# A change to a kernel

A Trainium2 kernel in raw Bass. Each change is traced through the code before it is run; then its result is given, and at the end why.

## The inputs

From the reference program:

~~~python
kernel_name = 'mk_conv_preact_d2_conv_nchw256_38b39b'
~~~

The reference program's inputs, by name, type and shape:

~~~text
x: float32 [8, 256, 64, 64]
L0_conv_w_qkv: float32 [768, 256]
L0_conv_w_kg: float32 [36, 192]
L0_conv_b_kg: float32 [36]
L0_conv_alpha: float32 []
L0_conv_beta: float32 []
L0_conv_w_proj: float32 [256, 256]
L1_conv_w_off: float32 [27, 256, 3, 3]
L1_conv_b_off: float32 [27]
L1_conv_w: float32 [256, 256, 3, 3]
~~~

## The kernel

This version passes the check below. Parts that the changes do not touch are left out, as marked.

~~~python
from contextlib import ExitStack
import concourse.bass as bass
from concourse import mybir
F32 = mybir.dt.float32
U32 = mybir.dt.uint32
I32 = mybir.dt.int32
BF16 = mybir.dt.bfloat16
ALU = mybir.AluOpType
ACT = mybir.ActivationFunctionType
AX = mybir.AxisListType
P = 128
C = 256
H = W = 64
L = H * W
CH = 512
NCH = L // CH
RO = 8
EW = W + 2
EH = H + 1
NE = EW * EH
NX = 8
NG = 10
NV = 6
NBANK = 6
NE_BUF = 8
NVT = 13
UNITS = NCH * 9
PAIRS = 2 * UNITS
LEAD = 30
LEAST = 4
BURST = 3
FIRST = 4
PROJ = 2
ADD = 2
LAST = 8
HOP = 3
NFIRST, NCONST = 9, 8
NST, ST = 6, 4
WEIGHT = {"st1": 5, "n.aggr": 2, "n.mean": 1, "n.dev": 4, "n.var": 1, "n.root": 1, "n.fin": 2,
          "qkv": 6, "s": 5, "ext": 6, "lt": 3, "soft.max": 5, "soft.mix": 9, "soft.turn": 3, "sel": 5, "pv": 8,
          "proj": 7, "proj.end": 8, "tp": 7, "om": 7, "ot": 4, "w.pos": 5, "w.mix": 11}
class Rotation:
    def __init__(self, n):
        self.idle = [(k, None) for k in range(n)]
        self.place, self.before, self.turn, self.fills = {}, {}, {}, {}
        self.count, self.filled = [0] * n, [0] * n
    def take(self, use):
        k, before = self.idle.pop(0)
        self.count[k] += 1
        self.filled[k] += use[0] != "lg"
        self.place[use], self.before[use] = k, before
        self.turn[use], self.fills[use] = self.count[k], self.filled[k]
    def give(self, use):
        self.idle.append((self.place[use], use))
def alternate(*streams):
    streams = list(streams)
    while streams:
        for g in list(streams):
            step = next(g, "end")
            if step == "end":
                streams.remove(g)
            else:
                yield step
def order_of_steps(NB):
    IDLE = ("idle",)
    have_kv, have_x1 = set(), set()
    offsets_run = [False]
    def hop(n):
        for _ in range(n):
            yield IDLE
    def norm(j, b):
        if j == 1:
            yield ("n.aggr", j, b)
            yield from hop(HOP)
        for kind in ("n.mean", "n.dev", "n.var", "n.root", "n.fin"):
            yield (kind, j, b)
            yield from hop(HOP)
    def stats1(b):
        for c in range(NCH):
            yield ("st1", b, c)
            if b > 0 and NCH * b + c + NST < NCH * NB:
                yield ("st1.load", *divmod(NCH * b + c + NST, NCH))
        yield ("st1.aggr", b)
    def qkv(b, c):
        yield ("xn", b, c)
        for n in range(8):
            yield ("qkv", b, c, n)
        have_kv.add((b, c))
        yield ("qkv.end", b, c)
    def scores(b, c):
        for bank in range(2):
            while bank == 1 and c + 1 < NCH and (b, c + 1) not in have_kv:
                yield IDLE
            for hp in range(2):
                yield ("s", b, c, bank, hp)
            yield IDLE
            yield ("ext", b, c, bank)
        yield ("lg.out", b, c)
        yield ("lt", b, c)
    def mix(b, c):
        alone = HOP if c == NCH - 1 else 0
        for kind in ("soft.max", "soft.exp", "soft.mix", "soft.turn", "soft.out"):
            yield (kind, b, c)
            yield from hop(alone)
        while c > 0 and (b, c - 1) not in have_x1:
            yield IDLE
        for hp in range(2):
            for bank in range(2):
                yield ("sel", b, c, bank, hp)
            yield from hop(1 + alone)
            yield ("pv", b, c, hp)
    def project(b, c):
        for _ in range(PROJ):
            yield IDLE
        for oh in range(2):
            yield ("proj", b, c, oh)
            for _ in range(ADD - 1):
                yield IDLE
        have_x1.add((b, c))
        yield ("proj.end", b, c)
    def first_scores(b):
        for _ in range(FIRST):
            yield IDLE
        yield from alternate(scores(b, 0), qkv(b, 1))
    def begin():
        for c in range(NCH):
            yield ("load_x", 0, c)
        yield from stats1(0)
        yield ("fold",)
        yield ("setup",)
        yield from norm(0, 0)
        yield ("load_late",)
        for n in range(NST):
            yield ("st1.load", 1, n)
        yield from qkv(0, 0)
        yield from first_scores(0)
    def layer0(b):
        for c in range(NCH):
            if b > 0 and c + 3 < NCH:
                yield ("load_x", b, c + 3)
            now = [mix(b, c)]
            if c + 2 < NCH:
                now.append(qkv(b, c + 2))
            if c + 1 < NCH:
                now.append(scores(b, c + 1))
            if c > 0:
                now.append(project(b, c - 1))
            if b == 0 and c + 1 < NB:
                now.append(stats1(c + 1))
            yield from alternate(*now)
        if b == 0:
            yield from alternate(hop(LAST), norm(0, 1))
        else:
            yield from hop(LAST)
        yield from project(b, NCH - 1)
        yield from norm(1, b)
        yield IDLE
    def offsets(b, c):
        if c + 1 < NCH:
            yield ("pd", b, c + 1)
        yield ("tp", b, c)
        for jj in range(3):
            yield ("om", b, c, jj)
        yield ("om.out", b, c)
        if b + 1 < NB and 1 <= c <= 3:
            yield ("load_x", b + 1, c - 1)
    def weights(b, c):
        yield ("ot", b, c)
        yield ("w.pos", b, c)
        yield ("w.exp", b, c)
        yield ("w.mix", b, c)
    def offset_phase(b):
        before = iter(())
        yield ("pd", b, 0)
        yield from hop(HOP)
        for c in range(NCH):
            beside = [qkv(b + 1, 0)] if c == NCH - 2 and b + 1 < NB else []
            yield from alternate(offsets(b, c), before, *beside)
            before = weights(b, c)
        yield from alternate(before, first_scores(b + 1) if b + 1 < NB else iter(()))
    def front(b):
        offsets_run[0] = False
        yield from layer0(b)
        offsets_run[0] = True
        yield from offset_phase(b)
        offsets_run[0] = False
    steps = list(begin())
    n = len(steps)
    steps += list(front(0))
    weigh = lambda s: max(WEIGHT.get(s[0], 0), LEAST)
    total = sum(weigh(s) for s in steps[n:] if s[0][:3] != "st1")
    for b in range(NB):
        fr = front(b + 1) if b + 1 < NB else iter(())
        done = 0
        def fill(n, done):
            step = 0
            while done < LEAD + n * total // (4 * UNITS) and step < BURST * total // (4 * UNITS):
                s = next(fr, None)
                if s is None:
                    break
                steps.append(s)
                step += weigh(s)
                done += weigh(s)
            return done
        def scale(m):
            if m < PAIRS:
                steps.append(("scale", b, m, not offsets_run[0]))
        steps.append(("gather", b, 0, NG))
        scale(0)
        scale(1)
        done = fill(0, done)
        for m in range(PAIRS):
            steps.append(("lerp", b, m))
            done = fill(2 * m + 1, done)
            steps.append(("turn", b, m - 1))
            if m > 0:
                steps.append(("gather", b, 2 * (m - 1) + NG, 2 * m + NG))
            scale(m + 2)
            done = fill(2 * m + 2, done)
        steps.append(("turn", b, PAIRS - 1))
        steps.append(("conv.end", b))
        steps.extend(fr)
    return steps
def rotations(steps):
    banks, prods = Rotation(NBANK), Rotation(NE_BUF)
    for s in steps:
        kind = s[0]
        b = s[2] if kind[:2] == "n." else s[1] if len(s) > 1 else 0
        g = b * NCH + s[2] if len(s) > 2 and kind[:2] != "n." else 0
        if kind in ("n.mean", "n.var"):
# ... lines 231 to 244 left out
        elif kind in ("s", "sel"):
# ... lines 246 to 273 left out
            if s[3] == 1:
                banks.give(("pj", g, 0))
            banks.take(("pj", g, s[3]))
        elif kind == "proj.end":
            banks.give(("pj", g, 1))
        elif kind == "tp":
            for i in range(3):
                banks.take(("tp", g, i))
        elif kind == "om":
            if s[3] == 0:
                for i in range(3):
                    banks.give(("tp", g, i))
                    prods.take(("tt", g, i))
                banks.take(("om", g))
        elif kind == "om.out":
            banks.give(("om", g))
            for i in range(3):
                prods.give(("tt", g, i))
        elif kind == "ot":
            banks.take(("ot", g))
        elif kind == "w.pos":
            banks.give(("ot", g))
        elif kind == "turn":
            if s[2] >= 0:
# ... lines 298 to 300 left out
TILES = (((1, 1, 5, 0), (2, 3, 7, 4)), ((-1, 0, 1, 0), (0, 0, 3, 1), (3, 5, 8, 4), (4, 7, 8, 7)))
OWN, BORDER = 0, 1
PLACES = ((1, 4, 1), (0, 4, 3))
ROWS = (((2, 2, 1), (1, 2, 3)), ((0, 6, 1), (0, 5, 2)))
def columns(ap, four, r):
    first, outer, inner = four
    return bass.AP(ap.tensor, ap.offset + W * first + r, [ap.ap[0], (W * outer, 2), (W * inner, 2), (3, (W + 2 - r) // 3)])
def runs(g):
    slot = 4 * g % NVT
    n = min(4, NVT - slot)
    return [(0, slot, n)] + ([(n, 0, 4 - n)] if n < 4 else [])
def scale_counts(steps):
    out, n = {}, {True: 0, False: 0}
    for s in steps:
        if s[0] == "scale":
            for i in range(2):
                n[s[3]] += 1
                out[2 * (s[1] * PAIRS + s[2]) + i] = (s[3], n[s[3]])
    return out
def build(nc, x, wqk, wv, wn, wkx, bkg, alpha, beta, wproj, woff, boff, wconv,
          ident, g8, selx, selp, band, selo, base, out):
    NB = x.shape[0]
    steps = order_of_steps(NB)
    banks, prods = rotations(steps)
    scaled = scale_counts(steps)
    ctx = ExitStack()
    with ctx:
        def sb(name, shape, dt=F32):
            return ctx.enter_context(nc.sbuf_tensor(name, shape, dt))
        def sem(name):
            return ctx.enter_context(nc.semaphore(name))
# ... lines 332 to 336 left out
        s_ident = sb("s_ident", [P, P])
# ... lines 338 to 349 left out
        X = [sb(f"X{i}", [P, 2, CH]) for i in range(NX)]
        R = sb("R", [P, 2, CH])
        XN = sb("XN", [P, 2, CH])
        KP = [sb(f"KP{i}", [P, 2, RO + 2, EW]) for i in range(3)]
        VP = sb("VP", [P, NVT, C + 36])
        QB = [sb(f"QB{i}", [P, 2, CH]) for i in range(2)]
        CB = sb("CB", [P, 16, 32], BF16)
        G = [sb(f"G{i}", [P, 1024]) for i in range(NG)]
        V = [sb(f"V{i}", [P, C]) for i in range(NV)]
        VT = [sb(f"VT{i}", [P, 2, CH]) for i in range(2)]
        IDX = [sb(f"IDX{i}", [P, 32 * 9], U32) for i in range(2)]
        WT = [sb(f"WT{i}", [P, 32 * 9, 4]) for i in range(2)]
        st1 = sb("st1", [P, 2, 8, 6])
# ... lines 363 to 368 left out
        gn2 = [sb(f"gn2_{i}", [P, 3, 2]) for i in range(2)]
        E = [sb(f"E{i}", [P, CH]) for i in range(NE_BUF)]
        ACX = sb("ACX", [P, 5 * C])
        AC = ACX[:, 0:2 * CH].rearrange("p (h n) -> p h n", h=2)
        LS = sb("LS", [P, CH])
        CT = ACX[:, 4 * C:5 * C].bitcast(BF16)
        sm = sb("sm", [P, 3, 16])
        SC = sb("SC", [P, 432])
        sd, se, sk = SC[:, 0:144], SC[:, 144:288], SC[:, 288:432]
        OM = LS
# ... lines 379 to 381 left out
        ps = [ctx.enter_context(nc.psum_tensor(f"ps{i}", [P, CH], F32)) for i in range(8)]
        CV = ps[0:2]
        BK = ps[2:8]
        WN = [G[1][:, :].rearrange("p (m i) -> p m i", i=C), G[2][:, 0:2 * C].rearrange("p (m i) -> p m i", i=C)]
        WK = G[3][:, 0:216].rearrange("p (m k) -> p m k", k=36)
        X1 = [nc.dram_tensor(f"x1_{i}", [P, 2, W * H], F32, kind="Internal").ap() for i in range(2)]
        T = [nc.dram_tensor(f"table{i}", [NE, 512], F32, kind="Internal").ap() for i in range(2)]
        d_first, d_const = sem("d_first"), sem("d_const")
        d_woff, d_wconv = sem("d_woff"), sem("d_wconv")
        d_zero = sem("d_zero")
# ... lines 392 to 394 left out
        d_t = [sem(f"d_t{i}") for i in range(NE_BUF)]
# ... lines 396 to 401 left out
        folded = sem("folded")
        conv = sem("conv")
        xn_done = sem("xn_done")
        root = sem("root")
        soft_exp = sem("soft_exp")
        fill = sem("fill")
        mask_exp = sem("mask_exp")
        act_scale = sem("act_scale")
        kv_zero = sem("kv_zero")
        setup = sem("setup")
        st1_done = sem("st1_done")
        aggr = [sem(f"aggr{j}") for j in range(2)]
        st2_done = sem("st2_done")
        nrm = sem("nrm")
        soft = sem("soft")
        kernel_done = sem("kernel_done")
        edge = sem("edge")
# ... lines 419 to 423 left out
        SOFT, WTS, NRM = 9, 19, 5
        def filled(use):
            return full[banks.place[use]], banks.fills[use]
        def freed(use):
            return free[banks.place[use]], banks.turn[use]
        def need_bank(e, use):
            if banks.turn[use] > 1:
                e.wait_ge(free[banks.place[use]], banks.turn[use] - 1)
        def need_prod(e, use):
            before = prods.before[use]
            if before is None:
                return
            if before[0] == "s":
                e.wait_ge(logit, 2 * before[1] + before[2] + 1)
            elif before[0] == "sel":
                e.wait_ge(*filled(("pv", before[1], before[3] // 2)))
            else:
                need_rows(e, prods.place[use], before[1])
        def kernels_by(g):
            return sum(3 * len(runs(n)) for n in range(g + 1))
        def kv_view(g):
            return KP[g % 3]
        def k_view(g):
            return KP[g % 3][:, :, :, :].rearrange("p h r w -> p h (r w)")[:, :, 0:CH]
        def chunk_of(t, c):
            return t.rearrange("(h p) n -> p h n", p=P)[:, :, c * CH:(c + 1) * CH]
        def need_kv_slot(e, b, c):
            g = b * NCH + c
            if c >= 3:
                e.wait_ge(*filled(("s", g - 2, 1, 3)))
            elif b > 0:
                e.wait_ge(*filled(("om", g - 3)))
            else:
                e.wait_ge(kv_zero, 3)
        def need_pd_slot(e, b, c):
            g = b * NCH + c
            if c >= 3:
                e.wait_ge(*filled(("om", g - 3)))
            else:
                e.wait_ge(*filled(("s", b * NCH + NCH - 1, 1, 3)))
        def edges_by(b, c):
            return 5 * b + (2, 3, 4, 4, 4, 4, 4, 5)[c]
        def need_rows(e, k, g):
            n = sum(v == k and key[0] == "tt" and key[1] <= g for key, v in prods.place.items())
            if n > 0:
                e.wait_ge(d_t[k], 32 * n)
        def norm_parts(j, b):
            if j == 1:
                return 2 + b, mv, gnt, gn2[b % 2]
            part = slice(0, 2) if b == 0 else slice(2, 2 * NB)
            return b, mv1[:, part, :], gnt1[:, :, part], gn1[:, :, part]
        def stat_place(b, c):
            n = NCH * (b - 1) + c
            return n % NST, n // NST
        def unit(u):
            return divmod(u, 9)
        block = ctx.enter_context(nc.Block())
        @block.sync
        def _(e):
            for c in range(NCH):
                e.dma_start(X[c][:, :, :], chunk_of(x[0, :, :], c)).then_inc(d_x[c], 16)
            for dst, src in ((s_g8[:, :], g8),
# ... lines 486 to 488 left out
                             (s_wv[:, :, 0:C], wv.rearrange("(h p) o -> p h o", p=P))):
                e.dma_start(dst, src).then_inc(d_first, 16)
            e.dma_start(row[0:1, 0:36], bkg).then_inc(d_first, 16)
            e.dma_start(row[0:1, 36:63], boff).then_inc(d_first, 16)
            e.dma_start(row[0:1, 63:64], alpha).then_inc(d_first, 16)
            e.dma_start(row[0:1, 64:65], beta).then_inc(d_first, 16)
            for dst, src in ((s_wqk[:, :, :], wqk.rearrange("(h p) o -> p h o", p=P)),
                             (s_ident[:, :], ident), (s_selx[:, :, :], selx), (s_band[:, :, :], band.bitcast(BF16)),
                             (s_selp[:, :, :], selp.bitcast(BF16)),
                             (s_wproj[:, :, :], wproj.rearrange("(h p) o -> p h o", p=P)),
                             (s_selo[:, :], selo), (s_base[:, :, :], base)):
                e.dma_start(dst, src).then_inc(d_const, 16)
            e.wait_ge(setup, 1)
            for i in range(2):
                e.dma_start(T[i][0:EW, 0:C], G[0][0:EW, 0:C]).then_inc(d_zero, 16)
                e.dma_start(T[i][(EH - 1) * EW:EH * EW, C:2 * C], G[0][0:EW, 0:C]).then_inc(d_zero, 16)
            for s in steps:
                kind = s[0]
                if kind == "load_late":
                    e.dma_start(s_woff[:, :, :, :], woff.rearrange("(h p) t o -> p h t o", p=P)).then_inc(d_woff, 16)
                    e.dma_start(s_wconv[:, :, :, :], wconv.rearrange("(h p) t o -> p h t o", p=P)).then_inc(d_wconv, 16)
                elif kind == "st1.load":
# ... lines 511 to 515 left out
                elif kind == "load_x" and s[1] > 0:
                    b, c = s[1:]
                    e.wait_ge(fill, (b - 1) * NCH + min(c + 2, NCH))
                    e.wait_ge(d_s[c], 16 * b)
                    e.dma_start(X[c][:, :, :], chunk_of(x[b, :, :], c)).then_inc(d_x[c], 16)
                elif kind == "proj.end":
                    b, c = s[1:]
                    e.wait_ge(*freed(("pj", b * NCH + c, 1)))
                    if b > 1:
                        e.wait_ge(d_r, 16 * ((b - 2) * NCH + c + 1))
                    e.dma_start(X1[b % 2][:, :, c * CH:(c + 1) * CH], X[c][:, :, :]).then_inc(d_s[c], 16)
                elif kind == "om.out":
                    b, c = s[1:]
                    g = b * NCH + c
                    if b > 1:
                        e.wait_ge(lerp[2], 2 * PAIRS * (b - 1))
                    for i in range(3):
                        e.wait_ge(*freed(("tp", g, i)))
                        k = prods.place["tt", g, i]
                        for half in range(2):
                            pos = (RO * c + 1 - half) * EW + 176 * i
                            dst = T[b % 2][pos:pos + 176, half * C:(half + 1) * C].rearrange("(a p) c -> p a c", p=88)
                            e.dma_start(dst, E[k][0:88, :].rearrange("p (a c) -> p a c", c=C)).then_inc(d_t[k], 16)
                elif kind in ("turn", "conv.end"):
                    b, m = s[1], s[2] if kind == "turn" else PAIRS
                    u, pair = divmod(m, 2)
                    c, t = unit(u)
                    if kind == "conv.end" or (t == 1 and pair == 1 and u > 8):
                        done = b * NCH + (c - 1 if kind == "turn" else NCH - 1)
                        e.wait_ge(resid, 2 * (done + 1))
                        e.dma_start(chunk_of(out[b, :, :], done % NCH), R[:, :, :]).then_inc(d_o, 16)
                    if kind == "turn" and t == 4 and pair == 0:
                        g = b * NCH + c
# ... lines 549 to 551 left out
                        e.dma_start(R[:, :, :], X1[b % 2][:, :, c * CH:(c + 1) * CH]).then_inc(d_r, 16)
            e.wait_ge(d_o, 16 * NB * NCH)
        @block.gpsimd
        def _(e):
# ... lines 556 to 559 left out
            for s in steps:
                kind = s[0]
                if kind == "gather":
                    b, lo, hi = s[1:]
                    for n in range(lo, min(hi, 2 * PAIRS)):
                        u, i = divmod(n, 4)
                        c, t = unit(u)
                        a = 2 * PAIRS * b + n
                        col = (4 * c + i) * 9 + t
                        if n == 0:
                            e.wait_ge(d_zero, 64)
                            e.wait_ge(st1_done, 16 * NB)
                            for k in range(NE_BUF):
                                need_rows(e, k, NCH * (b + 1) - 1)
                        if n % 36 == 0:
                            e.wait_ge(wts, WTS * (b * NCH + c + 1))
                        if a >= NG:
# ... lines 577 to 581 left out
        def _(e):
            e.wait_ge(d_first, 16 * NFIRST)
            def contract(oh, b, u):
                c, t = unit(u)
                g = b * NCH + c
                U = b * UNITS + u
# ... lines 588 to 593 left out
                for h in range(2):
                    mm = e.matmul(CV[oh][:, :], s_wconv[:, h, t, oh * P:(oh + 1) * P], VT[U % 2][:, h, :],
                                  start=(t == 0 and h == 0), stop=(t == 8 and h == 1))
                mm.then_inc(conv, 1)
            for s in steps:
                kind = s[0]
                if kind in ("n.mean", "n.var"):
# ... lines 601 to 604 left out
                    if kind == "n.mean":
                        e.wait_ge(aggr[j], 2 * (b + 1) if j == 1 or b == 0 else 2 * NB)
                    else:
                        e.wait_ge(nrm, NRM * k + 3)
                    src = stat[:, :, 0] if kind == "n.mean" else tmp[:, 2, :]
                    e.matmul(BK[banks.place[use]][:, 0:dst.shape[2]], s_g8[:, :], src, start=True, stop=True).then_inc(filled(use)[0], 1)
                elif kind == "fold":
                    for h in range(2):
                        for m in range(6):
                            mm = e.matmul(BK[banks.place["fold", 0]][:, 36 * h:36 * h + 36], WN[m // 4][:, m % 4, h * P:(h + 1) * P],
                                          WK[:, m, :], start=(m == 0), stop=(m == 5))
                    mm.then_inc(filled(("fold", 0))[0], 1)
                elif kind == "qkv":
                    b, c, n = s[1:]
# ... lines 619 to 629 left out
                    for h in range(2):
# ... lines 631 to 633 left out
                        else:
                            mm = e.matmul(bank[:, 0:C + 36], XN[:, h, (n - 4) * P:(n - 3) * P], s_wv[:, h, :],
                                          start=(h == 0), stop=(h == 1))
                    mm.then_inc(filled(use)[0], 1)
                elif kind == "s":
                    b, c, bank, hp = s[1:]
# ... lines 640 to 648 left out
                    for v in tiles:
                        t, lo, hi, at = v
                        for h in heads:
# ... lines 652 to 656 left out
                            if v is tiles[-1]:
                                mm.then_inc(filled(use)[0], 1)
                elif kind == "ext":
                    b, c, bank = s[1:]
# ... lines 661 to 667 left out
                    for of in (OWN, BORDER):
                        for r in range(3):
                            for h in range(4):
                                mm = e.matmul(columns(BK[banks.place["lg", g]][32 * h:32 * h + 32, :], ROWS[bank][of], r),
                                              s_selx[:, 2 * r + of, :],
                                              columns(E[prods.place["s", g, bank, h]][:, :], PLACES[of], r),
                                              start=False, stop=(bank == 1 and of == BORDER and r == 2))
                    mm.then_inc(logit, 1)
                elif kind == "lt":
                    g = s[1] * NCH + s[2]
# ... lines 678 to 680 left out
                    for i in range(4):
                        mm = e.transpose(BK[banks.place[use]][:, P * i:P * i + P], LS[:, P * i:P * i + P], s_ident[:, :])
                    mm.then_inc(filled(use)[0], 1)
                elif kind == "soft.turn":
                    g = s[1] * NCH + s[2]
                    use = ("cb", g)
                    if g == 0:
                        e.wait_ge(setup, 2)
                    e.wait_ge(soft, SOFT * (g + 1))
                    need_bank(e, use)
                    cbb = BK[banks.place[use]][:, :].bitcast(BF16)
                    for i in range(4):
                        mm = e.transpose(cbb[:, P * i:P * i + P], CB[:, 4 * i:4 * i + 4, :].rearrange("p h k -> p (h k)"), s_idb[:, :])
                    mm.then_inc(filled(use)[0], 1)
                elif kind == "sel":
                    b, c, bank, hp = s[1:]
# ... lines 697 to 702 left out
                    for of in (OWN, BORDER):
                        for r in range(3):
                            for h in heads:
# ... lines 706 to 709 left out
                                if of == BORDER and r == 2:
                                    mm.then_inc(filled(use)[0], 1)
                elif kind == "pv":
                    b, c, hp = s[1:]
# ... lines 714 to 719 left out
                    for t, lo, hi in ((0, 0, 3), (2, 3, 7), (4, 7, 8), (-1, 0, 1), (1, 1, 5), (3, 5, 8)) if c + 1 < NCH else (
# ... lines 721 to 725 left out
                        for h in (2 * hp, 2 * hp + 1):
                            mm = e.matmul(BK[banks.place[use]][64 * (h % 2):64 * (h % 2) + 64, W * lo:W * hi],
                                          VP[:, (4 * g + t) % NVT, 64 * h:64 * h + 64],
                                          E[prods.place["sel", g, bank, h]][:, W * at:W * (at + hi - lo)],
                                          start=(t == 0), stop=(t == 3 and lo == 5))
                    mm.then_inc(filled(use)[0], 1)
                elif kind == "proj":
                    b, c, oh = s[1:]
# ... lines 734 to 738 left out
                    for h in range(2):
                        mm = e.matmul(BK[banks.place[use]][:, :], s_wproj[:, h, oh * P:(oh + 1) * P], AC[:, h, :],
                                      start=(h == 0), stop=(h == 1))
                    mm.then_inc(filled(use)[0], 1)
                elif kind == "tp":
                    b, c = s[1:]
                    g = b * NCH + c
                    e.wait_ge(fill, g + 1)
                    e.wait_ge(edge, edges_by(b, c))
                    flat = kv_view(g)[:, :, :, :].rearrange("p h r w -> p h (r w)")
                    for i in range(3):
                        use = ("tp", g, i)
                        need_bank(e, use)
                        for a in range(2):
                            for h in range(2):
                                pos = EW + 88 * (2 * i + a)
                                mm = e.transpose(BK[banks.place[use]][0:88, (2 * a + h) * P:(2 * a + h + 1) * P],
                                                 flat[:, h, pos:pos + 88], s_ident[:, :])
                        mm.then_inc(filled(use)[0], 1)
                elif kind == "om":
                    b, c, jj = s[1:]
                    g = b * NCH + c
                    use = ("om", g)
                    if jj == 0:
                        need_bank(e, use)
                        if g == 0:
                            e.wait_ge(d_woff, 16)
                    for n in range(8 * jj, min(8 * jj + 8, 16)):
                        tap, h = divmod(n, 2)
                        ky, kx = divmod(tap, 3)
                        q = n % 4
# ... lines 770 to 777 left out
                    if jj == 2:
                        mm.then_inc(filled(use)[0], 1)
                elif kind == "ot":
                    g = s[1] * NCH + s[2]
                    use = ("ot", g)
                    e.wait_ge(*freed(("om", g)))
                    need_bank(e, use)
                    for i in range(4):
                        mm = e.matmul(BK[banks.place[use]][:, 27 * i:27 * i + 27], OM[:, P * i:P * i + P], s_selo[:, :],
                                      start=True, stop=True)
                    mm.then_inc(filled(use)[0], 1)
                elif kind == "turn" and s[2] >= 0:
                    b, m = s[1:]
                    u, pair = divmod(m, 2)
                    M = b * PAIRS + m
# ... lines 793 to 799 left out
                    for n in range(2):
                        for h in range(2):
                            mm = e.transpose(BK[banks.place[use]][:, 2 * P * h + P * n:2 * P * h + P * n + P],
                                             V[(2 * M + n) % NV][:, h * P:(h + 1) * P], s_ident[:, :])
                    mm.then_inc(filled(use)[0], 1)
                elif kind == "conv.end":
                    b = s[1]
# ... lines 807 to 810 left out
        def _(e):
            def evacuate(g, n):
                use = ("qkv", g, n)
                src = BK[banks.place[use]]
                e.wait_ge(*filled(use))
                if n < 2:
                    if n == 0 and g > 1:
                        e.wait_ge(*filled(("s", g - 2, 1, 3)))
                    dst, view = QB[g % 2][:, n, :], src[:, :]
                elif n < 4:
                    if n == 2:
                        need_kv_slot(e, *divmod(g, NCH))
                    dst, view = k_view(g)[:, n % 2, :], src[:, :]
                else:
                    if n == 4 and g > 2:
                        e.wait_ge(*filled(("pv", g - 3, 1)))
                    dst, view = VP[:, (4 * g + n - 4) % NVT, :], src[:, 0:C + 36]
                e.activation(dst, view, ACT.Copy).then_inc(freed(use)[0], 1)
            for s in steps:
                kind = s[0]
# ... lines 831 to 835 left out
                elif kind == "xn":
# ... lines 837 to 839 left out
                    if c == 0:
                        e.wait_ge(nrm, NRM * (1 if b == 0 else 2))
                    if g > 0:
                        e.wait_ge(*filled(("qkv", g - 1, 7)))
# ... lines 844 to 851 left out
                elif kind == "lg.out":
# ... lines 853 to 857 left out
                    elif g > 0:
                        e.wait_ge(*filled(("ot", g - 1)))
                    e.activation(LS[:, :], BK[banks.place[use]][:, :], ACT.Copy).then_inc(freed(use)[0], 1)
                elif kind == "soft.exp":
                    g = s[1] * NCH + s[2]
                    e.wait_ge(*freed(("lt", g)))
                    e.activation(se[:, :], sd[:, :], ACT.Exp).then_inc(soft_exp, 1)
                elif kind == "soft.out":
# ... lines 866 to 869 left out
                    if g > 0:
                        e.wait_ge(*filled(("sel", g - 1, 1, 3)))
                    e.activation(CT[:, :], BK[banks.place[use]][:, :].bitcast(BF16)[:, 0:CH], ACT.Copy).then_inc(freed(use)[0], 1)
                elif kind == "pv":
                    b, c, hp = s[1:]
# ... lines 875 to 877 left out
                    if g > 0 and hp == 0:
                        e.wait_ge(*filled(("pj", g - 1, 1)))
                    e.activation(AC[:, hp, :], BK[banks.place[use]][:, :], ACT.Copy).then_inc(freed(use)[0], 1)
                elif kind == "pd":
                    b, c = s[1:]
                    g = b * NCH + c
                    gn = gn2[b % 2]
                    PD = kv_view(g)
                    if c == 0:
                        e.wait_ge(nrm, NRM * (3 + b))
                    need_pd_slot(e, b, c)
                    for h in range(2):
# ... lines 890 to 893 left out
                            rows.append((c + 1, slice(RO + 1, RO + 2), slice(0, 1)))
                        for cc, to, of in rows:
                            a = e.activation(
                                PD[:, h, to, 1:W + 1], X[cc][:, h, :].rearrange("p (r w) -> p r w", w=W)[:, of, :],
                                ACT.Identity, bias=gn[:, 2, h:h + 1], scale=gn[:, 1, h:h + 1])
                    a.then_inc(fill, 1)
                elif kind == "om" and s[3] == 0:
                    b, c = s[1:3]
                    g = b * NCH + c
                    for i in range(3):
                        use = ("tp", g, i)
                        e.wait_ge(*filled(use))
                        need_prod(e, ("tt", g, i))
                        e.activation(E[prods.place["tt", g, i]][0:88, :], BK[banks.place[use]][0:88, :], ACT.Copy).then_inc(freed(use)[0], 1)
                elif kind == "om.out":
                    b, c = s[1:]
                    g = b * NCH + c
                    use = ("om", g)
                    e.wait_ge(*filled(use))
                    if c > 0:
                        e.wait_ge(*filled(("ot", g - 1)))
                    else:
                        e.wait_ge(*filled(("lt", g + NCH - 1)))
                    e.activation(OM[:, :], BK[banks.place[use]][:, :], ACT.Copy).then_inc(freed(use)[0], 1)
                elif kind == "w.exp":
                    g = s[1] * NCH + s[2]
                    e.wait_ge(*freed(("ot", g)))
                    e.activation(pq[:, :, :], pm[:, :, :], ACT.Exp, scale=-1.0).then_inc(mask_exp, 1)
                elif kind == "scale" and s[3]:
                    b, m = s[1:3]
# ... lines 924 to 927 left out
                    for i in range(2):
# ... lines 929 to 931 left out
                        e.activation(G[a % NG][:, 0:C], G[a % NG][:, 0:C], ACT.Copy,
                                     scale=WT[b % 2][:, col, 0:1]).then_inc(act_scale, 1)
                elif kind == "turn" and s[2] >= 0:
                    b, m = s[1:]
                    M = b * PAIRS + m
                    u, pair = divmod(m, 2)
                    U = b * UNITS + u
# ... lines 939 to 942 left out
                    e.activation(VT[U % 2][:, :, 2 * P * pair:2 * P * (pair + 1)],
                                 BK[banks.place[use]][:, :].rearrange("p (h n) -> p h n", h=2), ACT.Copy).then_inc(freed(use)[0], 1)
        @block.vector
        def _(e):
# ... lines 947 to 949 left out
            def by_head(ap):
                return ap.rearrange("p (a k) -> p a k", a=16)
            def each(ap16):
                return ap16.unsqueeze(2).broadcast_to([P, 16, 9])
            def banded(use, bank, lo, hi):
                e.wait_ge(*filled(use))
                need_prod(e, use)
                at = slice(W * lo, W * hi)
                unit_of = E[prods.place[use]]
                if use[0] == "s" and lo > 0:
                    e.memset(unit_of[:, 0:W * lo], 0.0)
                if use[0] == "s" and hi < RO:
                    e.memset(unit_of[:, W * hi:CH], 0.0)
                e.tensor_tensor(unit_of[:, at], BK[banks.place[use]][:, at], s_band[:, bank, at], ALU.mult).then_inc(freed(use)[0], 1)
            def dynamic_kernels(g):
                e.wait_ge(*freed(("qkv", g, 7)))
                if g == 0:
                    e.wait_ge(setup, 4)
                e.wait_ge(soft, SOFT * g)
                for first, slot, n in runs(g):
                    src = VP[:, slot:slot + n, C:C + 36].rearrange("p t (h k) -> p t h k", h=4)
                    dst = sk[:, 36 * first:36 * (first + n)].rearrange("p (t h k) -> p t h k", t=n, h=4)
                    bias = s_ab[:, :].rearrange("p (h k) -> p h k", h=4).unsqueeze(1).broadcast_to([P, n, 4, 9])
                    for part, to, of in ((slice(64, 128), slice(0, 9), slice(0, 9)), (slice(0, 64), slice(0, 6), slice(3, 9)),
                                         (slice(0, 64), slice(6, 9), slice(0, 3))):
                        e.tensor_tensor(dst[part, :, :, to], src[part, :, :, of], bias[part, :, :, of], ALU.add).then_inc(kernel_done, 1)
            def add_projection(b, c, oh):
                use = ("pj", b * NCH + c, oh)
                e.wait_ge(*filled(use))
                e.tensor_tensor(X[c][:, oh, :], BK[banks.place[use]][:, :], X[c][:, oh, :], ALU.add).then_inc(freed(use)[0], 1)
            def add_residual(g, oh):
                c = g % NCH
                last = (g // NCH) * UNITS + 9 * c + 8
                e.wait_ge(conv, 2 * last + oh + 1)
                if oh == 0:
                    e.wait_ge(d_r, 16 * (g + 1))
                e.tensor_tensor(R[:, oh, :], CV[oh][:, :], R[:, oh, :], ALU.add).then_inc(resid, 1)
            for s in steps:
                kind = s[0]
                if kind == "st1":
# ... lines 990 to 999 left out
                    for h in range(2):
                        e.bn_stats(st1[:, h, c, :], src[:, h, :]).then_inc(st1_done, 1)
                elif kind == "st1.aggr":
                    b = s[1]
                    e.wait_ge(st1_done, 16 * (b + 1))
                    for h in range(2):
                        e.bn_aggr(mv1[:, 2 * b + h, :], st1[:, h, :, :].rearrange("p a b -> p (a b)")).then_inc(aggr[0], 1)
                elif kind == "setup":
                    e.wait_ge(d_const, 16 * NCONST)
                    e.tensor_copy(s_idb[:, :], s_ident[:, :]).then_inc(setup, 1)
                    e.wait_ge(bcast, 3)
                    e.tensor_scalar(s_ab[:, :], s_ab[:, :], s_al[:, 0:1], None, ALU.mult).then_inc(setup, 1)
# ... lines 1012 to 1100 left out
                elif kind == "pd":
                    b, c = s[1:]
                    PD = kv_view(b * NCH + c)
# ... lines 1104 to 1164 left out
                elif kind == "lerp":
# ... lines 1166 to 1168 left out
                    M = b * PAIRS + m
# ... lines 1170 to 1262 left out
def kernel(**inputs):
# ... lines 1264 to 1269 left out
    args = {n: nc.dram_tensor(f"in_{n}", a.shape, mybir.dt.from_np(a.dtype), kind="ExternalInput").ap()
            for n, a in arrays.items()}
    out = nc.dram_tensor("out", (nb, C, L), F32, kind="ExternalOutput").ap()
# ... lines 1273 to 1276 left out
~~~

## The check

Each version is built for the chip and then run in the instruction-level simulator with its race detector on. The run must end, and the outputs must be finite and agree with the reference within bounds. A version can fail by a data race, a semaphore race, a deadlock, NaN or inf, wrong values, a read of memory that it has not written, or a refusal by the build. The simulator fills memory that was never written with NaN and refuses most reads of bytes that still belong to an earlier tile. The race detector takes semaphore waits and drains, with what follows from them, as order. Queue order serves between TensorE's matmuls and transposes, except in the row-tile case below; on another engine it does not order a compute instruction's write after an earlier compute instruction's read, whatever the distance. It also counts as data races, when nothing orders them, two engines on one PSUM bank and 32-partition quadrant, reads included; two matmuls from different row tiles of one tiling mode into one bank and quadrant; and two Pool instructions in which different Q7 cores both read or both write the same 16 partitions, the cores being counted from each operand's start partition. A wait on an engine's compute instruction covers its earlier compute instructions. Most reads of SBUF or PSUM bytes last written under another tensor's name are refused, padding included.

## Change 1, to the kernel above

~~~diff
--- before.py
+++ after.py
@@ -1,4 +1,5 @@
 from contextlib import ExitStack
+from itertools import chain
 import concourse.bass as bass
 from concourse import mybir
 F32 = mybir.dt.float32
@@ -34,11 +35,13 @@
 ADD = 2
 LAST = 8
 HOP = 3
+CHAIN = 5
+OFFSETS = 400
 NFIRST, NCONST = 9, 8
 NST, ST = 6, 4
 WEIGHT = {"st1": 5, "n.aggr": 2, "n.mean": 1, "n.dev": 4, "n.var": 1, "n.root": 1, "n.fin": 2,
           "qkv": 6, "s": 5, "ext": 6, "lt": 3, "soft.max": 5, "soft.mix": 9, "soft.turn": 3, "sel": 5, "pv": 8,
-          "proj": 7, "proj.end": 8, "tp": 7, "om": 7, "ot": 4, "w.pos": 5, "w.mix": 11}
+          "proj": 7, "proj.end": 8, "tx": 3, "tp": 4, "tp.out": 3, "om": 7, "ot": 4, "w.pos": 5, "w.mix": 11}
 class Rotation:
     def __init__(self, n):
         self.idle = [(k, None) for k in range(n)]
@@ -63,7 +66,7 @@
                 yield step
 def order_of_steps(NB):
     IDLE = ("idle",)
-    have_kv, have_x1 = set(), set()
+    have_kv, have_x1, have_w = set(), set(), set()
     offsets_run = [False]
     def hop(n):
         for _ in range(n):
@@ -99,15 +102,17 @@
         yield ("lt", b, c)
     def mix(b, c):
         alone = HOP if c == NCH - 1 else 0
+        if c == 0:
+            yield from hop(CHAIN)
         for kind in ("soft.max", "soft.exp", "soft.mix", "soft.turn", "soft.out"):
             yield (kind, b, c)
-            yield from hop(alone)
+            yield from hop(CHAIN if kind == "soft.mix" and c in (0, NCH - 2) else 2 * CHAIN if kind == "soft.mix" and alone else alone)
         while c > 0 and (b, c - 1) not in have_x1:
             yield IDLE
         for hp in range(2):
             for bank in range(2):
                 yield ("sel", b, c, bank, hp)
-            yield from hop(1 + alone)
+            yield from hop(2 + alone)
             yield ("pv", b, c, hp)
     def project(b, c):
         for _ in range(PROJ):
@@ -155,10 +160,18 @@
         yield from project(b, NCH - 1)
         yield from norm(1, b)
         yield IDLE
+    def table(b):
+        yield ("tx", b, 0)
+        yield ("tx", b, 1)
+        yield from hop(HOP)
+        for c in range(NCH):
+            yield ("tp", b, c)
+            yield ("tp.out", b, c)
+            if c + 2 < NCH:
+                yield ("tx", b, c + 2)
     def offsets(b, c):
         if c + 1 < NCH:
             yield ("pd", b, c + 1)
-        yield ("tp", b, c)
         for jj in range(3):
             yield ("om", b, c, jj)
         yield ("om.out", b, c)
@@ -169,28 +182,35 @@
         yield ("w.pos", b, c)
         yield ("w.exp", b, c)
         yield ("w.mix", b, c)
-    def offset_phase(b):
+        have_w.add((b, c))
+    def first_offsets(b):
+        yield from alternate(table(b), chain([("pd", b, 0)], hop(HOP)))
+        yield from offsets(b, 0)
+        yield from weights(b, 0)
+    def rest_of_offsets(b):
         before = iter(())
-        yield ("pd", b, 0)
-        yield from hop(HOP)
-        for c in range(NCH):
+        for c in range(1, NCH):
             beside = [qkv(b + 1, 0)] if c == NCH - 2 and b + 1 < NB else []
             yield from alternate(offsets(b, c), before, *beside)
             before = weights(b, c)
         yield from alternate(before, first_scores(b + 1) if b + 1 < NB else iter(()))
     def front(b):
-        offsets_run[0] = False
-        yield from layer0(b)
-        offsets_run[0] = True
-        yield from offset_phase(b)
-        offsets_run[0] = False
+        if b > 0:
+            offsets_run[0] = True
+            yield from rest_of_offsets(b - 1)
+            offsets_run[0] = False
+        if b < NB:
+            yield from layer0(b)
+            offsets_run[0] = True
+            yield from first_offsets(b)
+            offsets_run[0] = False
     steps = list(begin())
     n = len(steps)
     steps += list(front(0))
     weigh = lambda s: max(WEIGHT.get(s[0], 0), LEAST)
-    total = sum(weigh(s) for s in steps[n:] if s[0][:3] != "st1")
+    total = OFFSETS + sum(weigh(s) for s in steps[n:] if s[0][:3] != "st1")
     for b in range(NB):
-        fr = front(b + 1) if b + 1 < NB else iter(())
+        fr = front(b + 1)
         done = 0
         def fill(n, done):
             step = 0
@@ -202,12 +222,17 @@
                 step += weigh(s)
                 done += weigh(s)
             return done
-        def scale(m):
+        def scale(m, done):
             if m < PAIRS:
+                while (b, m // 18) not in have_w:
+                    s = next(fr)
+                    steps.append(s)
+                    done += weigh(s)
                 steps.append(("scale", b, m, not offsets_run[0]))
+            return done
         steps.append(("gather", b, 0, NG))
-        scale(0)
-        scale(1)
+        done = scale(0, done)
+        done = scale(1, done)
         done = fill(0, done)
         for m in range(PAIRS):
             steps.append(("lerp", b, m))
@@ -215,7 +240,7 @@
             steps.append(("turn", b, m - 1))
             if m > 0:
                 steps.append(("gather", b, 2 * (m - 1) + NG, 2 * m + NG))
-            scale(m + 2)
+            done = scale(m + 2, done)
             done = fill(2 * m + 2, done)
         steps.append(("turn", b, PAIRS - 1))
         steps.append(("conv.end", b))
@@ -277,18 +302,18 @@
         elif kind == "proj.end":
             banks.give(("pj", g, 1))
         elif kind == "tp":
-            for i in range(3):
+            for i in range(2):
                 banks.take(("tp", g, i))
+        elif kind == "tp.out":
+            for i in range(2):
+                banks.give(("tp", g, i))
+                prods.take(("tt", g, i))
+                prods.give(("tt", g, i))
         elif kind == "om":
             if s[3] == 0:
-                for i in range(3):
-                    banks.give(("tp", g, i))
-                    prods.take(("tt", g, i))
                 banks.take(("om", g))
         elif kind == "om.out":
             banks.give(("om", g))
-            for i in range(3):
-                prods.give(("tt", g, i))
         elif kind == "ot":
             banks.take(("ot", g))
         elif kind == "w.pos":
@@ -405,6 +430,7 @@
         root = sem("root")
         soft_exp = sem("soft_exp")
         fill = sem("fill")
+        tx_done = sem("tx_done")
         mask_exp = sem("mask_exp")
         act_scale = sem("act_scale")
         kv_zero = sem("kv_zero")
@@ -466,7 +492,7 @@
         def need_rows(e, k, g):
             n = sum(v == k and key[0] == "tt" and key[1] <= g for key, v in prods.place.items())
             if n > 0:
-                e.wait_ge(d_t[k], 32 * n)
+                e.wait_ge(d_t[k], 64 * n)
         def norm_parts(j, b):
             if j == 1:
                 return 2 + b, mv, gnt, gn2[b % 2]
@@ -500,8 +526,11 @@
                 e.dma_start(dst, src).then_inc(d_const, 16)
             e.wait_ge(setup, 1)
             for i in range(2):
-                e.dma_start(T[i][0:EW, 0:C], G[0][0:EW, 0:C]).then_inc(d_zero, 16)
-                e.dma_start(T[i][(EH - 1) * EW:EH * EW, C:2 * C], G[0][0:EW, 0:C]).then_inc(d_zero, 16)
+                rows = T[i].rearrange("(y x) c -> y x c", x=EW)
+                e.dma_start(rows[0, 1:W + 1, 0:C], G[0][0:W, 0:C]).then_inc(d_zero, 16)
+                e.dma_start(rows[EH - 1, 1:W + 1, C:2 * C], G[0][0:W, 0:C]).then_inc(d_zero, 16)
+                e.dma_start(rows[:, 0, :], G[0][0:EH, 0:2 * C]).then_inc(d_zero, 16)
+                e.dma_start(rows[:, EW - 1, :], G[0][0:EH, 0:2 * C]).then_inc(d_zero, 16)
             for s in steps:
                 kind = s[0]
                 if kind == "load_late":
@@ -524,18 +553,20 @@
                     if b > 1:
                         e.wait_ge(d_r, 16 * ((b - 2) * NCH + c + 1))
                     e.dma_start(X1[b % 2][:, :, c * CH:(c + 1) * CH], X[c][:, :, :]).then_inc(d_s[c], 16)
-                elif kind == "om.out":
+                elif kind == "tp.out":
                     b, c = s[1:]
                     g = b * NCH + c
                     if b > 1:
                         e.wait_ge(lerp[2], 2 * PAIRS * (b - 1))
-                    for i in range(3):
+                    rows = T[b % 2].rearrange("(y x) c -> y x c", x=EW)
+                    for i in range(2):
                         e.wait_ge(*freed(("tp", g, i)))
                         k = prods.place["tt", g, i]
                         for half in range(2):
-                            pos = (RO * c + 1 - half) * EW + 176 * i
-                            dst = T[b % 2][pos:pos + 176, half * C:(half + 1) * C].rearrange("(a p) c -> p a c", p=88)
-                            e.dma_start(dst, E[k][0:88, :].rearrange("p (a c) -> p a c", c=C)).then_inc(d_t[k], 16)
+                            for r in range(2):
+                                y = RO * c + 4 * i + r + 1 - half
+                                e.dma_start(rows[y:y + 3:2, 1:W + 1, half * C:(half + 1) * C].rearrange("a w c -> w a c"),
+                                            E[k][W * r:W * r + W, :].rearrange("p (a c) -> p a c", c=C)).then_inc(d_t[k], 16)
                 elif kind in ("turn", "conv.end"):
                     b, m = s[1], s[2] if kind == "turn" else PAIRS
                     u, pair = divmod(m, 2)
@@ -567,7 +598,7 @@
                         a = 2 * PAIRS * b + n
                         col = (4 * c + i) * 9 + t
                         if n == 0:
-                            e.wait_ge(d_zero, 64)
+                            e.wait_ge(d_zero, 128)
                             e.wait_ge(st1_done, 16 * NB)
                             for k in range(NE_BUF):
                                 need_rows(e, k, NCH * (b + 1) - 1)
@@ -743,23 +774,22 @@
                 elif kind == "tp":
                     b, c = s[1:]
                     g = b * NCH + c
-                    e.wait_ge(fill, g + 1)
-                    e.wait_ge(edge, edges_by(b, c))
-                    flat = kv_view(g)[:, :, :, :].rearrange("p h r w -> p h (r w)")
-                    for i in range(3):
+                    e.wait_ge(tx_done, g + 1)
+                    for i in range(2):
                         use = ("tp", g, i)
                         need_bank(e, use)
                         for a in range(2):
                             for h in range(2):
-                                pos = EW + 88 * (2 * i + a)
-                                mm = e.transpose(BK[banks.place[use]][0:88, (2 * a + h) * P:(2 * a + h + 1) * P],
-                                                 flat[:, h, pos:pos + 88], s_ident[:, :])
+                                mm = e.transpose(BK[banks.place[use]][:, (2 * a + h) * P:(2 * a + h + 1) * P],
+                                                 QB[c % 2][:, h, (2 * i + a) * P:(2 * i + a + 1) * P], s_ident[:, :])
                         mm.then_inc(filled(use)[0], 1)
                 elif kind == "om":
                     b, c, jj = s[1:]
                     g = b * NCH + c
                     use = ("om", g)
                     if jj == 0:
+                        e.wait_ge(fill, g + 1)
+                        e.wait_ge(edge, edges_by(b, c))
                         need_bank(e, use)
                         if g == 0:
                             e.wait_ge(d_woff, 16)
@@ -814,8 +844,10 @@
                 src = BK[banks.place[use]]
                 e.wait_ge(*filled(use))
                 if n < 2:
-                    if n == 0 and g > 1:
+                    if n == 0 and g % NCH > 1:
                         e.wait_ge(*filled(("s", g - 2, 1, 3)))
+                    elif n == 0 and g > 1:
+                        e.wait_ge(*filled(("tp", g - 2, 1)))
                     dst, view = QB[g % 2][:, n, :], src[:, :]
                 elif n < 4:
                     if n == 2:
@@ -897,14 +929,27 @@
                                 PD[:, h, to, 1:W + 1], X[cc][:, h, :].rearrange("p (r w) -> p r w", w=W)[:, of, :],
                                 ACT.Identity, bias=gn[:, 2, h:h + 1], scale=gn[:, 1, h:h + 1])
                     a.then_inc(fill, 1)
-                elif kind == "om" and s[3] == 0:
-                    b, c = s[1:3]
-                    g = b * NCH + c
-                    for i in range(3):
+                elif kind == "tx":
+                    b, c = s[1:]
+                    g = b * NCH + c
+                    gn = gn2[b % 2]
+                    if c == 0:
+                        e.wait_ge(nrm, NRM * (3 + b))
+                    if c < 2:
+                        e.wait_ge(*filled(("s", b * NCH + NCH - 1, 1, 3)))
+                    else:
+                        e.wait_ge(*filled(("tp", g - 2, 1)))
+                    for h in range(2):
+                        a = e.activation(QB[c % 2][:, h, :], X[c][:, h, :], ACT.Identity, bias=gn[:, 2, h:h + 1], scale=gn[:, 1, h:h + 1])
+                    a.then_inc(tx_done, 1)
+                elif kind == "tp.out":
+                    b, c = s[1:]
+                    g = b * NCH + c
+                    for i in range(2):
                         use = ("tp", g, i)
                         e.wait_ge(*filled(use))
                         need_prod(e, ("tt", g, i))
-                        e.activation(E[prods.place["tt", g, i]][0:88, :], BK[banks.place[use]][0:88, :], ACT.Copy).then_inc(freed(use)[0], 1)
+                        e.activation(E[prods.place["tt", g, i]][:, :], BK[banks.place[use]][:, :], ACT.Copy).then_inc(freed(use)[0], 1)
                 elif kind == "om.out":
                     b, c = s[1:]
                     g = b * NCH + c
~~~

### Trace

1. Hunks in order.
- Imports and constants: `chain`, `CHAIN`, `OFFSETS`, weights for `tx`, `tp`, `tp.out`.
- `mix`: longer hops, so only step order moves.
- `table(b)`: steps `tx`, `tp`, `tp.out`; `offsets` loses `tp`.
- `first_offsets`, `rest_of_offsets`, `front`: chunks 1..7 of a batch's offsets move into that batch's own convolution. `have_w` and the `scale` loop guard this.
- `rotations`: two banks and two E slots per chunk, an E slot given back at `tp.out`.
- `need_rows` 64 per use; new semaphore `tx_done`.
- Zero DMAs: eight, onto T's first and last row and its two border columns; `d_zero` 128.
- Sync `tp.out` stores; TensorE `tp` reads QB; `om` inherits the `fill` and `edge` waits.
- ScalarE: `evacuate` wait for QB, new `tx`, new `tp.out`.

2. Does the table receive every byte? T has 65 x 66 rows of 512. For i=0, r=0, half=0, c=0: y=1, so rows 1 and 3 receive image rows 0 and 2. The transpose puts pixel 64r+w of block a on partition 64r+w, columns 256a+128h, so `E[k][W*r:W*r+W]` split as (a c) gives image row 2a+r+4i. Last trip c=7, i=1, r=1, half 0: y=62, slice 62:65:2 gives 62 and 64, inside 65. Half 1 ends at row 63. Row 0 half 0, row 64 half 1 and columns 0 and 65 remain, and the four zero DMAs per table write exactly those, disjointly. Eight DMAs at 16 make 128, as the gather's wait says. Coverage is complete.

3. Is the zero source wide enough? `rows[:, 0, :]` takes `G[0][0:EH, 0:2 * C]`, 65 partitions by 512 columns; the old source was 66 partitions by 256. The instruction that zeroes G[0] is among the lines left out, so columns 256 to 511 cannot be confirmed. This stays an unseen risk. Until the first gather the visible aliases use G[1], G[2] and G[3], and the gather waits `d_zero` first, so no printed write interferes.

4. QB as staging. `tx` c=0 and c=1 wait `filled(("s", b*NCH+7, 1, 3))`, the last score matmul, whose completion covers earlier TensorE reads. `tx` c=2 waits `tp(g-2,1)`, the last reader of QB[0]. Step order is tx0, tx1, tp0, tp.out0, tx2, so the wait never points forward. The next batch's `evacuate` at g=8 writes QB[0] after `tp(6,1)`, at g=9 QB[1] after `tp(7,1)`; at g=10 it waits `s(8,1,3)` of the same batch. n=1 follows n=0 on the same queue after the same wait. Closed by the `elif n == 0 and g > 1` line.

5. X under `tx`. X is final once `nrm` reaches NRM*(3+b), awaited at c=0. A reload of X[0] for batch 1 waits `fill >= 2`, that is pd(0,1). All `tx` of the table precede pd(0,1) on ScalarE, because `offsets(b,0)` starts after `alternate(table, ...)` ends, and a wait on that engine covers its earlier work. Reads of X are safe.

6. E slots and `d_t`. When `table` begins, scores and sel have handed back all eight slots, so take/give/take pops different slots. Chunks 0..3 use eight, chunks 4..7 the same eight again. For a second use `before` is tt of g-4, and `need_rows` counts only keys up to g-4: n=1 gives 64, which is four DMAs of 16. The first use after scores waits `logit` or `pv`. A later `s` in batch 1 waits 128. Every wait demands the full total of DMAs issued so far on that slot, so the skill's warning about two DMAs sharing a semaphore does not bite.

7. Could one idle slot make `take, give, take` return the same k and a self-wait? That needs seven slots busy; no score or sel step runs beside `table`. It does not arise.

8. `tp` operands: fp32 QB [128,128] against the fp32 identity, into 128 columns of a 2 KiB bank; four fill it. ScalarE copies 128 partitions by 512 to E after `filled`. Sync waits `freed` before storing. All are legal.

9. Removed waits: the old `tp` waited `fill` and `edge` for KP. KP is now read by `om` alone, and `om` waits both at jj=0, before its first matmul. `need_pd_slot` still waits `om(g-3)`.

10. Does the gather deadlock on weights of its own batch? `gather` for n=36 comes in step m=14 and waits WTS*(8b+2). Vector meanwhile needs gathers 28..35 for lerps 14..17, issued before. `scale(18)` at m=16 forces `weights(b,1)` into the step list first. Those steps run on TensorE, ScalarE and Vector, and no printed line of theirs needs the blocked Pool queue. Scale steps up to pair 17 read n at most 35. The same spacing holds at n=252: step m=122, scale(126) at m=124. No cycle appears.

11. Can `next(fr)` in `scale` raise StopIteration? `have_w.add` runs only on resumption after `w.mix`; for b=NB-1 and chunk 7 that resumption ends the generator. But `fill` uses `next(fr, None)`. The remaining work is about 400 weight, while `total` is several times that, so each fill adds several units and drains it long before m=124. Then (b,7) is already in `have_w`.

12. Shared WT and IDX: chunks 1..7 are written while chunk 0's columns are in use, at distinct columns, with gathers gated per chunk. The wait lines inside lerp and w.mix are left out.

13. Hops in `mix`. At c=0 soft.mix falls in round 8, while lt(0,1) must wait for have_kv (0,2) and falls near round 15. At c=6 soft.mix is round 3 and lt(7) round 10. So the shared `sd` is still consumed first. For E slots sel holds at most 4 and s at most 4, total 8, fitting. The bank rules are partly left out; the table now takes two banks instead of three.

14. T reuse: `tp.out` for b>1 waits `lerp[2]` at 2*PAIRS*(b-1), batch b-2 consumed, and those steps come earlier. Gathers wait all rows of the batch through `need_rows(e, k, NCH*(b+1)-1)`, whose stores are now all in `table`.

15. Weighing: no printed line fails. The riskiest new access is QB staging, closed by the `tp(g-2, 1)` waits. What remains is the unseen width of the G[0] zeroing, and the unseen bank rotation under the new hops. The forecast is a pass.

Verdict before the run: it passes the check (chance of passing: 77 in 100).

### Result

The version passed the check. It also gave the right result on a Trainium2 chip.

## Why change 1 passed

A near version failed with a data race:

~~~text
RaceCondition: Single-core race (core 0)
WRITE(table0) without proper synchronization with prior op WRITE(table0) that updates d_zero to 16, but this WRITE only waited on d_zero >= 0. Both are SDMA packets (numbered per (queue, engine) ring, over the whole run, in the order their producers registered them): prior is packets on HWDGE queue of SP (qSPDynamicHW) engines 0,1,2,3,4,5,6,7,8,9,10 (#25 on engine 0); current is packets on HWDGE queue of SP (qSPDynamicHW) engines 0,1,2,3,4,5,6,7,8,9,10,11,12 (#27 on engine 0): same ring (engine 0), but no packet from #25 up to (not including) #27 carries DMB or WB, and a bit on the later packe [cut]
[cut]
~~~

From that version to this one:

~~~diff
--- before.py
+++ after.py
@@ -528,6 +528,6 @@
             for i in range(2):
                 rows = T[i].rearrange("(y x) c -> y x c", x=EW)
-                e.dma_start(rows[0, :, 0:C], G[0][0:EW, 0:C]).then_inc(d_zero, 16)
-                e.dma_start(rows[EH - 1, :, C:2 * C], G[0][0:EW, 0:C]).then_inc(d_zero, 16)
+                e.dma_start(rows[0, 1:W + 1, 0:C], G[0][0:W, 0:C]).then_inc(d_zero, 16)
+                e.dma_start(rows[EH - 1, 1:W + 1, C:2 * C], G[0][0:W, 0:C]).then_inc(d_zero, 16)
                 e.dma_start(rows[:, 0, :], G[0][0:EH, 0:2 * C]).then_inc(d_zero, 16)
                 e.dma_start(rows[:, EW - 1, :], G[0][0:EH, 0:2 * C]).then_inc(d_zero, 16)
~~~

The risk lies in the zero stores to T, issued back to back by Sync with no wait between them. Their order would matter only if two named one byte. `rows[0, 1:W + 1, 0:C]` and `rows[EH - 1, 1:W + 1, C:2 * C]` stop short of columns 0 and 65. `rows[:, 0, :]` and `rows[:, EW - 1, :]` own those columns in all 65 rows. The four stores per table are therefore disjoint. The `tp.out` stores use `1:W + 1` as well, with half 0 in rows 1 to 64 and half 1 in rows 0 to 63, so they miss the zeroed cells.

The near version wrote `rows[0, :, 0:C]`, all 66 columns, so cells (0,0) and (0,65) were also written by the column stores, and the last row overlapped them at (64,0) and (64,65). Its message names two writes to `table0`, the prior one bringing `d_zero` to 16 and the current one waiting on 0. Engines 0 to 10 and 0 to 12 fit 66 and 65 outer elements. The pair is likely the first row store and the first column store.

The deciding rule stands in the message and in the Trainium skill's DMA page: a shared ring does not order two DMAs' writes. Both near stores read rows meant to be zero, so harm on a chip is doubtful; no chip run of the near version is shown.

The trace in hindsight. Step 2 decided it: it enumerated the rows and found that the zero stores write the remaining cells "exactly those, disjointly". It did not spell out that an overlap would have been an unordered pair of DMA writes, and step 15 put the greatest risk on QB staging instead.

No step's conclusion is false. Step 9's "KP is now read by `om` alone" is worded too widely: it holds for the image that `pd` writes, while KP also holds the K that `evacuate` writes through `k_view` and whose slot `need_kv_slot` guards by waiting on `s`. The recounts agree: 62 and 64 at the last store, 64 per E slot use, gather 36 at m=14 and 252 at m=122, `soft.mix` in round 8 against `lt` in round 15.

Step 3 left open whether G[0] is zeroed over 512 columns; the simulator pass and the chip result settle that nothing unwritten reached the output. Steps 12 and 13 rested partly on left-out lines (lerp and `w.mix` waits, bank rules); the pass settles them for this run.

To carry over. When a change splits the initialisation of a DRAM tensor into several DMAs with no wait between them, list the rows and columns each one names and check the corners: a shared issuing queue does not order their writes, even when the values are equal.
